# A change to a kernel

A Trainium2 kernel in raw Bass. Each change is traced through the code before it is run; then its result is given, and at the end why.

## The kernel

This version passes the check below. Parts that the changes do not touch are left out, as marked.

~~~python
from contextlib import ExitStack
import concourse.bass as bass
from concourse import mybir
P = 128
F32 = mybir.dt.float32
BF16 = mybir.dt.bfloat16
ALU = mybir.AluOpType
ACT = mybir.ActivationFunctionType
AX = mybir.AxisListType
LN_EPS = 1e-5
RMS_EPS = 1e-6
QUANT_EPS = 1e-6
N_HEADS = 4
EXP_LN = "natural_log_exp_and_others"
# ... lines 15 to 21 stand in the diff
    STATE = d["m0_Alog"].shape[2]
    HALVES = d["m0_Alog"].shape[0]
    FFN_H = d["gateT"].shape[1]
    FB = (FFN_H + P - 1) // P
    FFN_ROWS = [min(P, FFN_H - P * j) for j in range(FB)]
    MH = d["fcT"].shape[1] // P
    E = d["w1"].shape[0]
    MOE_H = d["w2"].shape[1]
    MB = MOE_H // P
    QB = T // P
# ... lines 32 to 37 stand in the diff
        def sb(name, shape, dt=F32):
            return ctx.enter_context(nc.sbuf_tensor(name, shape, dt))
        bank = ctx.enter_context(nc.psum_tensor("bank", [P, 8, T], F32))
        sems = {}
# ... lines 42 to 47 left out
        ident = sb("ident", [P, P])
        center = sb("center", [P, P])
        mean_d = sb("mean_d", [P, P])
        mean_h = sb("mean_h", [P, P])
# ... lines 52 to 59 stand in the diff
        one_col = sb("one_col", [P, 1])
        M = []
        for m in range(2):
            M.append(dict(
# ... lines 64 to 75 left out
        wgate = sb("wgate", [P, FFN_H])
        wup = sb("wup", [P, FFN_H])
        wdown = sb("wdown", [P, FB, D])
        fc = sb("fc", [P, MH * P])
        proj = sb("proj", [P, MH, D])
        lnw = sb("lnw", [P, MH])
        lnb = sb("lnb", [P, MH])
# ... lines 83 to 89 stand in the diff
        xl = sb("xl", [P, T])
        xn = [sb(f"xn{m}", [P, PAD + T]) for m in range(2)]
        rstd_m = sb("rstd_m", [P, T])
        xs = sb("xs", [P, HALVES, T])
# ... lines 94 to 98 left out
        delta = sb("delta", [P, HALVES, T])
        du = sb("du", [P, HALVES, T])
        yd = du
        dbu = sb("dbu", [P, 2, HALVES, T])
        hst = sb("hst", [P, 2, HALVES, T])
        sp_abs, sp_max = hst[:, 0], hst[:, 1]
        hc = sb("hc", [P, 4, HALVES, T])
        csb = sb("csb", [P, 2, T])
        winx = [hst[:, 0, 0, 0:HALVES * P], hst[:, 1, 0, 0:HALVES * P]]
        xkeep = sb("xkeep", [P, T])
        h0 = sb("h0", [P, T])
        nrm = sb("nrm", [P, T])
# ... lines 111 to 119 left out
        gs = sb("gs", [P, 4, T])
        gc = sb("gc", [P, 4, T])
        prob, probT = gs, gc
        x1 = sb("x1", [P, T])
# ... lines 124 to 142 stand in the diff
        MBANK, DBANK = 0, 6
        GROUPS, n = [], 0
        while n < STATE:
            size = 2 if n % PAIR_EVERY == 0 and n + 1 < STATE else 1
            GROUPS.append(tuple(range(n, n + size)))
            n += size
        GROUP_OF = [g for g, group in enumerate(GROUPS) for _ in group]
        PAIRS_UP_TO = [sum(len(x) == 2 for x in GROUPS[:g + 1]) for g in range(len(GROUPS))]
# ... lines 151 to 157 stand in the diff
                ("conv", 2), ("z", 2), ("xs", 2), ("zs", 2), ("proj", 1), ("dtrows", 1),
                ("hi", 1), ("rest", 1), ("mid", 1), ("midcopy", 1), ("lo", 1), ("dtp", 2),
                ("spabs", 2), ("spmax", 2), ("spexp", 1), ("spln", 1), ("delta", 1), ("du", 1),
# ... lines 161 to 166 left out
                ("attT", 1), ("o_mm", 1), ("h1", 1),
                ("gate_mm", FB), ("up_mm", FB), ("gs", FB), ("gu", FB), ("down_mm", 1),
# ... lines 169 to 182 stand in the diff
        def seq(t, k):
            return t[:, k, :] if isinstance(k, int) else t[:, bass.ds(k, 1), :].rearrange("p o t -> p (o t)")
        early, late = [], []
        early += [(dst[:], d[key]) for dst, key in ((center, "center"), (mean_d, "mean_d"), (norm_m, "norm_m"))]
        for m in range(2):
# ... lines 188 to 193 left out
            early.append((M[m]["wdt"][:], d[f"m{m}_dtT"]))
            early.append((M[m]["db"][:], d[f"m{m}_db"]))
            early.append((M[m]["A"][:], d[f"m{m}_Alog"].rearrange("h p n -> p h n")))
            early.append((M[m]["dskip"][:], d[f"m{m}_D"]))
# ... lines 198 to 210 stand in the diff
        @block.sync
        def _(sp):
            def load_x(k):
                sp.dma_start(xin[:], d["xT"][bass.ds(k, 1), :, :].rearrange("o p t -> (o p) t")) \
                    .then_inc(sems["x_loaded"], 16)
            load_x(0)
            for dst, src in early:
# ... lines 218 to 231 stand in the diff
                if step == 3:
                    pool.wait_ge(sems["ffn_res"], nth(k, "ffn_res"))
                    pool.tensor_tensor(x1[:], nrm[:], xkeep[:], ALU.add).then_inc(sems["x1"], 1)
            def mamba(c, side):
                for step in range(HEAD):
                    side(step)
                for n in range(STATE):
# ... lines 239 to 243 left out
                    pool.tensor_tensor(hc[:, n % 4], hst[:, n % 2],
                                       csb[:, n % 2:n % 2 + 1, :].to_broadcast([P, HALVES, T]),
                                       ALU.mult).then_inc(sems["hc"], 1)
                    if len(GROUPS[GROUP_OF[n]]) == 2 and GROUPS[GROUP_OF[n]][1] == n:
                        pool.wait_ge(sems["hc"], nth(c, "hc", n + 1))
                        pool.tensor_tensor(hc[:, (n - 1) % 4], hc[:, (n - 1) % 4], hc[:, n % 4], ALU.add) \
                            .then_inc(sems["pair"], 1)
            mamba(0, lambda step: None)
            with pool.Fori(1, SEQS) as k:
                mamba(2 * k - 1, lambda step: ff_side(k - 1, step))
# ... lines 254 to 259 stand in the diff
            act.wait_ge(sems["early_loaded"], 16 * len(early))
            for m in range(2):
                act.activation(M[m]["A"][:], M[m]["A"][:], ACT.Exp).then_inc(sems["setup_act"], 1)
            act.wait_ge(sems["setup_dve"], 1)
            def inverse_root(norm, i, var_bank, eps, tile):
                act.wait_ge(sems[norm + "_var"], nth(i, norm + "_var"))
                act.activation(tile[:], bank[:, var_bank, :], ACT.Ln, bias=eps[:]).then_inc(sems[norm + "_logged"], 1)
                act.wait_ge(sems[norm + "_logged"], nth(i, norm + "_logged"))
                act.activation(tile[:], tile[:], ACT.Exp, scale=-0.5).then_inc(sems[norm + "_rstd"], 1)
            def head_norm(c, m, k):
                act.wait_ge(sems["ln_centered"], nth(c, "ln_centered"))
                act.activation(rstd_m[:], bank[:, 0, :], ACT.Square).then_inc(sems["ln_squared"], 1)
                inverse_root("ln", c, 1, eps_ln, rstd_m)
                if m == 0:
                    act.wait_ge(sems["ln_done"], nth(c, "ln_done"))
                    act.activation(rstd_m[:], xl[:], ACT.Square).then_inc(sems["rms_squared"], 1)
                    inverse_root("rms", k, 1, eps_rms, rstd_m)
            def head_silu(c, m, follows):
                for h in range(HALVES):
# ... lines 279 to 281 left out
                    act.activation(xs[:, h], bank[:, 2 + h, :], ACT.Silu, bias=M[m]["cb"][:, h:h + 1]) \
                        .then_inc(sems["xs"], 1)
# ... lines 284 to 289 left out
            def mamba(c, m, side, follower=None):
# ... lines 291 to 313 left out
                act.wait_ge(sems["delta"], nth(c, "delta"))
                act.wait_ge(sems["spmax"], nth(c, "spmax", 2))
                for n in range(STATE):
                    for h in range(HALVES):
                        if n >= 1:
                            act.wait_ge(sems["scan"], nth(c, "scan", 2 * n - 1 + h))
                        act.activation(bank[:, 2 + h, :], delta[:, h], ACT.Exp,
                                       scale=w["A"][:, h, n:n + 1]).then_inc(sems["dA"], 1)
                    act.wait_ge(sems["cbc"], nth(c, "cbc", n + 1))
                    if n >= 2:
                        act.wait_ge(sems["hc"], nth(c, "hc", n - 1))
# ... lines 325 to 329 left out
            def attention_side(k, step):
                if step == 0:
                    act.wait_ge(sems["res"], nth(side_res(k), "res"))
                    act.activation(rstd_d[:], h0[:], ACT.Square).then_inc(sems["dn_squared"], 1)
                    act.activation(xkeep[:], xin[:], ACT.Copy).then_inc(sems["xkeep"], 1)
# ... lines 335 to 343 left out
                if 0 <= i < TILES:
# ... lines 345 to 349 left out
                    act.activation(prob[:, i % 2, 0:keys], bank[:, DBANK + i % 2, 0:keys], ACT.Exp,
                                   bias=nmax[:, i:i + 1], accum_out=psums[:, j, h:h + 1]) \
# ... lines 352 to 369 left out
            def ff_side(k, step):
# ... lines 371 to 378 left out
                            .then_inc(sems["gs"], 1)
# ... lines 380 to 385 left out
                if step == 8:
                    for j in range(MH):
                        act.wait_ge(sems["fc_mm"], nth(k, "fc_mm", j + 1))
                        act.activation(gs[:, j], bank[:, DBANK + j % 2, :], ACT.Gelu).then_inc(sems["gelu"], 1)
                    act.preload_act_table_set(EXP_LN)
                if step == 12:
                    act.wait_ge(sems["gcen"], nth(k, "gcen"))
                    act.activation(gs[:], gc[:], ACT.Square).then_inc(sems["dn_squared"], 1)
# ... lines 394 to 410 left out
            slot_pair(SEQS - 1, True)
            for step in range(SIDE_STEPS):
                ff_side(SEQS - 1, step)
# ... lines 414 to 439 stand in the diff
            dve.memset(eps_rms[:], RMS_EPS)
            dve.memset(ones[:], 1.0)
# ... lines 442 to 445 left out
            for m in range(2):
# ... lines 447 to 449 left out
                dve.tensor_tensor(w["cw"][:], w["cw"][:], winx[m].unsqueeze(1).to_broadcast([P, TAPS, HALVES * P]),
                                  ALU.mult).then_inc(sems["folded"], 1)
            def ternary_weights():
                dve.wait_ge(sems["late_loaded"], 16 * len(late))
                last = [1]
                def step_done(ins):
                    ins.then_inc(sems["setup_dve"], 1)
                    last[0] += 1
                    dve.wait_ge(sems["setup_dve"], last[0])
# ... lines 459 to 475 left out
                dve.wait_ge(sems["ln_rstd"], nth(c, "ln_rstd"))
                dve.tensor_tensor(xl[:] if m == 0 else xn[1][:, PAD:], bank[:, 0, :], rstd_m[:], ALU.mult) \
                    .then_inc(sems["ln_done"], 1)
# ... lines 479 to 483 left out
            def mamba(c, m, k, side, follower=None):
# ... lines 485 to 503 left out
                dve.tensor_tensor(delta[:], sp_max, sp_abs, ALU.add).then_inc(sems["delta"], 1)
                dve.wait_ge(sems["delta"], nth(c, "delta"))
                dve.tensor_tensor(du[:], delta[:], xs[:], ALU.mult).then_inc(sems["du"], 1)
                side(4)
                side(5)
                dve.wait_ge(sems["du"], nth(c, "du"))
# ... lines 510 to 522 left out
                        dve.wait_ge(sems["hc"], nth(c, "hc", n - 1))
# ... lines 524 to 539 left out
                dst, res = (h0[:], xl[:]) if m == 0 else (seq(x3, k), x2[:])
                dve.tensor_tensor(dst, bank[:, 1, :], res, ALU.add).then_inc(sems["res"], 1)
# ... lines 542 to 565 left out
            def ff_side(k, step):
# ... lines 567 to 572 left out
                        dve.wait_ge(sems["gs"], nth(k, "gs", j + 1))
# ... lines 574 to 582 left out
                if step == 11:
                    dve.wait_ge(sems["gmean"], nth(k, "gmean"))
                    dve.tensor_tensor(gc[:], gs[:], bank[:, DBANK:DBANK + 1, :].to_broadcast([P, MH, T]),
                                      ALU.subtract).then_inc(sems["gcen"], 1)
                if step == 15:
                    dve.wait_ge(sems["pj_mm"], nth(k, "pj_mm"))
                    dve.wait_ge(sems["dn_rstd"], nth(4 * k + 3, "dn_rstd"))
                    dve.tensor_tensor(h1[:], bank[:, DBANK, :], rstd_d[:], ALU.mult).then_inc(sems["pj_scaled"], 1)
# ... lines 591 to 605 left out
            with dve.Fori(1, SEQS - 1) as k:
                slot_pair(k, False)
            slot_pair(SEQS - 1, True)
            for step in range(SIDE_STEPS):
# ... lines 610 to 656 stand in the diff
                return pe.matmul(dst, lhsT, rhs, start=start, stop=stop)
            def ternary_weights():
                pe.wait_ge(sems["setup_dve"], 3)
                pe.wait_ge(sems["res"], 1)
                mm(bank[:, 0, 0:2], ones[:], absr[:]).then_inc(sems["setup_pe"], 1)
                pe.wait_ge(sems["setup_dve"], SETUP_DONE[0] - 1)
                for j in range(MH):
                    last = mm(bank[:, 0, 2:3], proj[:, j, :], lnb[:, j:j + 1], j == 0, j == MH - 1)
                last.then_inc(sems["setup_pe"], 1)
                pe.wait_ge(sems["setup_dve"], SETUP_DONE[0])
            def variance(norm, i, dst_bank, tile):
                pe.wait_ge(sems[norm + "_squared"], nth(i, norm + "_squared"))
                mm(bank[:, dst_bank, :], mean_d[:], tile[:]).then_inc(sems[norm + "_var"], 1)
            def head_norm(c, m, k):
                if m == 0:
                    pe.wait_ge(sems["x_loaded"], nth(k, "x_loaded", 16))
                else:
                    pe.wait_ge(sems["x2"], nth(k, "x2"))
                mm(bank[:, 0, :], center[:], (xin if m == 0 else x2)[:]).then_inc(sems["ln_centered"], 1)
                variance("ln", c, 1, rstd_m)
            def head_conv(c, m, k, follows):
# ... lines 678 to 681 left out
                    pe.wait_ge(sems["ln_done"], nth(c, "ln_done"))
                for h in range(HALVES):
                    for tap in range(TAPS):
                        last = mm(bank[:, 2 + h, :], M[m]["cw"][:, tap, P * h:P * h + P], xn[m][:, tap:tap + T],
# ... lines 686 to 691 left out
            def mamba(c, m, k, side, late_side, follower=None):
# ... lines 693 to 698 left out
                for h in range(HALVES):
                    pe.wait_ge(sems["xs"], nth(c, "xs", h + 1))
                    last = mm(bank[0:rows, 0, :], w["wx"][:, h, :], xs[:, h], h == 0, h == HALVES - 1)
# ... lines 702 to 721 left out
                def accumulate(g):
                    first = GROUPS[g][0]
                    if len(GROUPS[g]) == 2:
                        pe.wait_ge(sems["pair"], nth(c, "pair", PAIRS_UP_TO[g]))
                    else:
                        pe.wait_ge(sems["hc"], nth(c, "hc", first + 1))
                    for h in range(HALVES):
                        last = mm(bank[:, 4 + h, :], ident[:], hc[:, first % 4, h], g == 0, g == len(GROUPS) - 1)
# ... lines 730 to 774 left out
            def attention_late(k, step):
# ... lines 776 to 794 left out
                if step == SIDE_STEPS - 1:
                    pe.wait_ge(sems["att"], nth(k, "att"))
                    for j in range(QB):
                        last = pe.transpose(bank[:, DBANK, P * j:P * j + P], att[:, j, :], ident[:])
# ... lines 799 to 801 left out
            def ff_side(k, step):
# ... lines 803 to 808 left out
                            pe.wait_ge(sems["gs"], nth(k, "gs", j - 1))
# ... lines 810 to 814 left out
                            pe.wait_ge(sems["gs"], nth(k, "gs", j + 2))
# ... lines 816 to 819 left out
                if step == 3:
                    for j, rows in enumerate(FFN_ROWS):
                        pe.wait_ge(sems["gu"], nth(k, "gu", max(j + 1, 2)))
                        last = mm(bank[:, DBANK, :], wdown[0:rows, j, :], gc[0:rows, j], j == 0, j == FB - 1)
# ... lines 824 to 837 left out
                if step == 10:
                    pe.wait_ge(sems["gelu"], nth(k, "gelu", MH))
                    for j in range(MH):
                        last = mm(bank[:, DBANK, :], mean_h[:], gs[:, j], j == 0, j == MH - 1)
                    last.then_inc(sems["gmean"], 1)
                if step == 13:
                    pe.wait_ge(sems["dn_squared"], nth(4 * k + 3, "dn_squared"))
                    for j in range(MH):
                        last = mm(bank[:, DBANK + 1, :], mean_h[:], gs[:, j], j == 0, j == MH - 1)
                    last.then_inc(sems["dn_var"], 1)
                if step == 14:
                    for j in range(MH):
                        last = mm(bank[:, DBANK, :], projw[:, j, :], gc[:, j], j == 0, j == MH - 1)
                    last.then_inc(sems["pj_mm"], 1)
# ... lines 852 to 870 left out
            for step in range(SIDE_STEPS):
                ff_side(SEQS - 1, step)
            pe.wait_ge(sems["res"], nth(2 * SEQS - 2, "res"))
            head_norm(2 * SEQS - 1, 1, SEQS - 1)
# ... lines 875 to 914 stand in the diff
    from concourse import mybir
    from concourse.bass_utils import run_bass_kernel_spmd
    a = {k: np.asarray(v) for k, v in a.items()}
    x = a["L0_attn_x"]
    SEQS, T, D = x.shape
    f32 = np.float32
    half_cols = lambda v: v.reshape(2, 128).T
    STATE, E, QB, BCR = 16, 8, T // 128, 32
    xp = a["L0_attn_x_proj_w"]
    eye = np.eye(128, dtype=f32)
    pick = np.zeros((3 * BCR, BCR, 128), f32)
# ... lines 926 to 934 stand in the diff
    put = {
        "xT": x.transpose(0, 2, 1),
# ... lines 937 to 944 stand in the diff
        "m0_cb": half_cols(a["L0_attn_conv_b"]), "m0_wx": xp.T, "m0_dtT": a["L0_attn_dt_w"].T,
        "m0_db": half_cols(a["L0_attn_dt_b"]), "m0_Alog": a["L0_attn_A_log"].reshape(2, 128, STATE),
# ... lines 947 to 959 left out
    for name in ("pick", "ident16", "causal"):
        put[name] = put[name].astype(ml_dtypes.bfloat16)
    nc = bacc.Bacc("TRN2", target_bir_lowering=False, num_devices=1)
    arrays, dram = {}, {}
    for name, v in put.items():
# ... lines 965 to 971 stand in the diff
~~~

## The check

Each version is built for the chip and then run in the instruction-level simulator with its race detector on. The run must end, and the outputs must be finite and agree with the reference within bounds. A version can fail by a data race, a semaphore race, a deadlock, NaN or inf, wrong values, a read of memory that it has not written, or a refusal by the build. The simulator fills memory that was never written with NaN and refuses most reads of bytes that still belong to an earlier tile.

## Change 1, to the kernel above

~~~diff
--- before.py
+++ after.py
@@ -15,7 +15,7 @@
 PAIR_EVERY = 3
 PER = {}
 SETUP_DONE = []
-def build(nc, d, out):
+def build(nc, d, sorted_rows, out):
     SEQS, D, T = d["xT"].shape
     TAPS = d["m0_cw"].shape[0]
     PAD = TAPS - 1
@@ -32,6 +32,10 @@
     HD = D // N_HEADS
     SCALE = float(HD) ** -0.5
     BCR = 2 * STATE
+    G = SEQS * QB
+    NT = d["blank"].shape[0] // P
+    ROW = d["blank"].shape[1]
+    MEAN, RSTD, PROB, TOKEN = D, D + 1, D + 2, D + 3
     DTR = {0: 1, 1: d["m1_dtT"].shape[0]}
     assert D == P and T == 512 and HALVES == 2
     with ExitStack() as ctx:
@@ -52,8 +56,12 @@
         ones = sb("ones", [P, P])
         causal = sb("causal", [P, P], BF16)
         pick = sb("pick", [3 * BCR, BCR, P], BF16)
-        eminus = sb("eminus", [P, QB, E])
-        rowpick = sb("rowpick", [E, E, P])
+        eminus = sb("eminus", [P, E])
+        token_id = sb("token_id", [P, G])
+        earlier = sb("earlier", [P, P])
+        new_expert = sb("new_expert", [P, E, G])
+        tile_starts = sb("tile_starts", [P, G])
+        tile_id = sb("tile_id", [P, NT])
         ident16 = sb("ident16", [P, P], BF16)
         eps_ln = sb("eps_ln", [P, 1])
         eps_rms = sb("eps_rms", [P, 1])
@@ -83,7 +91,7 @@
         projw = sb("projw", [P, MH, D])
         projb = sb("projb", [P, 1])
         router = sb("router", [P, E])
-        router_b = sb("router_b", [1, E])
+        router_b = sb("router_b", [P, E])
         w1 = sb("w1", [P, E, 2 * MOE_H])
         w2 = sb("w2", [P, E, MB, D])
         xin = sb("xin", [P, T])
@@ -124,19 +132,34 @@
         att = x1[:].rearrange("p (j n) -> p j n", j=QB)
         x2 = sb("x2", [P, T])
         x3 = sb("x3", [P, SEQS, T])
-        n3 = nrm
-        lg = sb("lg", [P, QB, E])
-        lmax = sb("lmax", [P, QB])
-        le = sb("le", [P, QB, E])
-        lsum = sb("lsum", [P, QB])
-        lprob = sb("lprob", [P, QB])
-        eqm = sb("eqm", [P, QB, E])
-        cand = sb("cand", [P, QB, E])
-        first = sb("first", [P, QB])
-        onehot = sb("onehot", [P, QB, E])
-        gate = sb("gate", [P, QB, E])
-        gateT = sb("gateT", [E, T])
-        gbc, es, eg, ey = hst[:, 0], hst[:, 1], delta, du
+        router_c = sb("router_c", [P, E])
+        stats = sb("stats", [P, G, 6])
+        meanvar = sb("meanvar", [P, G, 2])
+        lg = sb("lg", [P, G, E])
+        lmax = sb("lmax", [P, G])
+        le = sb("le", [P, G, E])
+        lsum = sb("lsum", [P, G])
+        cand = sb("cand", [P, G, E])
+        first = sb("first", [P, G])
+        onehot = sb("onehot", [P, E, G])
+        upto = sb("upto", [P, E, G])
+        place = sb("place", [P, E, G])
+        starts = sb("starts", [P, E, G])
+        tiles_of = sb("tiles_of", [P, E])
+        tiles_upto = sb("tiles_upto", [P, E])
+        tiles_before = sb("tiles_before", [P, E])
+        row_f = sb("row_f", [P, G])
+        row_of = sb("row_of", [P, G], mybir.dt.uint32)
+        past = sb("past", [P, NT, E])
+        expert_f = sb("expert_f", [P, NT])
+        expert_of = sb("expert_of", [P, NT], mybir.dt.int32)
+        target = sb("target", [P, 2], mybir.dt.uint32)
+        trows = hc[:].rearrange("p a h t -> p (a h t)")[:, 0:G * ROW].rearrange("p (g w) -> p g w", w=ROW)
+        srows = hc[:].rearrange("p a h t -> p (a h t)")[:, 0:NT * ROW].rearrange("p (g w) -> p g w", w=ROW)
+        nrow = gs[:, 0, 0:2 * D].rearrange("p (s n) -> p s n", s=2)
+        xT = gs[:, 1, 0:2 * P].rearrange("p (s n) -> p s n", s=2)
+        orow = gs[:, 2, 0:2 * D].rearrange("p (s n) -> p s n", s=2)
+        es, ey, eyT = delta, du, xs
         absr = sb("absr", [P, 2])
         thr = sb("thr", [P, 4])
         qtmp, qtmp2 = x1, x2
@@ -151,7 +174,7 @@
         TILES = N_HEADS * QB
         for name, per in (
                 ("early_loaded", 0), ("late_loaded", 0), ("folded", 0), ("setup_dve", 0), ("setup_act", 0), ("setup_pe", 0),
-                ("x_loaded", 16), ("out_stored", 16), ("xkeep", 1), ("outs_ready", 1),
+                ("x_loaded", 16), ("out_stored", 16), ("xkeep", 1),
                 ("ln_centered", 1), ("ln_squared", 1), ("ln_var", 1), ("ln_logged", 1), ("ln_rstd", 1), ("ln_done", 1),
                 ("rms_squared", 1), ("rms_var", 1), ("rms_logged", 1), ("rms_rstd", 1), ("rms_done", 1),
                 ("dn_squared", 1), ("dn_var", 1), ("dn_logged", 1), ("dn_rstd", 1), ("dn_done", 1), ("dn_centered", 1),
@@ -169,14 +192,18 @@
                 ("ffn_res", 1), ("x1", 1),
                 ("fc_mm", MH), ("gelu", MH), ("gmean", 1), ("gcen", 1), ("pj_mm", 1), ("pj_scaled", 1),
                 ("x2", 1),
-                ("logit_mm", 1), ("lmax", 1), ("lsub", 1), ("lexp", 1), ("lsum", 1), ("lprob", 1),
-                ("eqm", 1), ("cand", 1), ("first", 1), ("onehot", 1), ("gate", 1), ("gateT_mm", 1),
-                ("gateT", 1), ("gbc_mm", E), ("gbc", E), ("ea_mm", E * MB), ("eg_mm", E * MB),
-                ("es", E * MB), ("eg", E * MB), ("ey", E * MB), ("ew2", E * MB)):
+("router_mm", 1), ("router_c", 1), ("xrow_mm", SEQS), ("xrow", SEQS), ("logit_mm", 1), ("stats", G),
+                ("meanvar", G), ("mlog", 1), ("rstd", 1), ("lscaled", 1), ("lbiased", 1), ("lmax", 1), ("lsub", 1),
+                ("lexp", 1), ("lsum", 1), ("eqm", 1), ("cand", 1), ("first", 1), ("onehot", 1), ("count_mm", 1),
+                ("route", 0), ("rows_made", 0), ("row_of", 1), ("experts", 1), ("scattered", 16), ("blanked", 16),
+                ("srows_first", 16), ("srows_rest", 16),
+                ("nrow", 1), ("xT_mm", 1), ("xT", 1), ("ea_mm", 1), ("eg_mm", 1), ("es", 1), ("ey", 1),
+                ("eyT_mm", 1), ("eyT", 1), ("down_e", 1), ("target", 1), ("orow", 1)):
             PER[name] = per
             sems[name] = ctx.enter_context(nc.semaphore(name))
         def nth(i, name, k=1):
             return i * PER[name] + k
+        FIRST_TILES = 4
         HEAD = 6
         SIDE_STEPS = HEAD + STATE
         TILE0 = 3
@@ -198,13 +225,15 @@
             early.append((M[m]["wo"][:], d[f"m{m}_wo"].rearrange("(h p) n -> p h n", p=P)))
         early += [(pick[:], d["pick"]), (ident[:], d["ident"])]
         late += [(dst[:], d[key]) for dst, key in (
-            (mean_h, "mean_h"), (causal, "causal"), (ident16, "ident16"), (eminus, "eminus"), (rowpick, "rowpick"),
+            (mean_h, "mean_h"), (causal, "causal"), (ident16, "ident16"), (eminus, "eminus"), (token_id, "token_id"),
+            (earlier, "earlier"), (new_expert, "new_expert"), (tile_starts, "tile_starts"), (tile_id, "tile_id"),
             (norm_a, "norm_a"), (norm_f, "norm_f"), (wq, "qT"), (wk, "kT"), (wv, "vT"), (wo, "oT"),
-            (wgate, "gateT"), (wup, "upT"), (fc, "fcT"), (router, "router"), (router_b, "router_b"),
+            (wgate, "gateT"), (wup, "upT"), (fc, "fcT"), (router, "router"),
             (lnw, "lnw"), (lnb, "lnb"))]
         for j, rows in enumerate(FFN_ROWS):
             late.append((wdown[0:rows, j, :], d["downT"][P * j:P * j + rows, :]))
         late.append((proj[:], d["projT"].rearrange("(j p) n -> p j n", p=P)))
+        late.append((router_b[:], d["router_b"].to_broadcast([P, E])))
         late.append((w1[:], d["w1"].rearrange("e p n -> p e n")))
         late.append((w2[:], d["w2"].rearrange("e (j p) n -> p e j n", p=P)))
         block = ctx.enter_context(nc.Block())
@@ -218,14 +247,14 @@
                 sp.dma_start(dst, src).then_inc(sems["early_loaded"], 16)
             for dst, src in late:
                 sp.dma_start(dst, src).then_inc(sems["late_loaded"], 16)
+            sp.dma_start(sorted_rows, d["blank"]).then_inc(sems["blanked"], 16)
             with sp.Fori(1, SEQS) as k:
                 sp.wait_ge(sems["xkeep"], nth(k - 1, "xkeep"))
                 load_x(k)
-            with sp.Fori(0, SEQS) as b:
-                sp.wait_ge(sems["outs_ready"], nth(b, "outs_ready"))
-                sp.dma_start(out[bass.ds(b, 1), :, :].rearrange("o p t -> (o p) t"), seq(x3, b)) \
-                    .then_inc(sems["out_stored"], 16)
-            sp.wait_ge(sems["out_stored"], 16 * SEQS)
+            sp.wait_ge(sems["scattered"], nth(0, "scattered", 16 * G))
+            by_tile = sorted_rows.rearrange("(i p) w -> p i w", p=P)
+            sp.dma_start(srows[:, 0:FIRST_TILES, :], by_tile[:, 0:FIRST_TILES, :]).then_inc(sems["srows_first"], 16)
+            sp.dma_start(srows[:, FIRST_TILES:, :], by_tile[:, FIRST_TILES:, :]).then_inc(sems["srows_rest"], 16)
         @block.gpsimd
         def _(pool):
             def ff_side(k, step):
@@ -254,6 +283,17 @@
                 mamba(2 * k, lambda step: None)
             ff_side(SEQS - 1, 3)
             mamba(2 * SEQS - 1, lambda step: None)
+            pool.wait_ge(sems["blanked"], 16)
+            pool.wait_ge(sems["rows_made"], 5)
+            pool.wait_ge(sems["row_of"], 1)
+            for g in range(G):
+                pool.indirect_dma_start(sorted_rows, bass.IndirectOffsetOnAxis(row_of[:, g:g + 1], 0),
+                                        trows[:, g, :], None).then_inc(sems["scattered"], 16)
+            for i in range(NT):
+                pool.wait_ge(sems["orow"], nth(i, "orow"))
+                pool.indirect_dma_start(out, bass.IndirectOffsetOnAxis(target[:, i % 2:i % 2 + 1], 0),
+                                        orow[:, i % 2, :], None).then_inc(sems["out_stored"], 16)
+            pool.wait_ge(sems["out_stored"], 16 * NT)
         @block.scalar
         def _(act):
             act.preload_act_table_set(EXP_LN)
@@ -414,26 +454,50 @@
             head_norm(2 * SEQS - 1, 1, SEQS - 1)
             head_silu(2 * SEQS - 1, 1, True)
             mamba(2 * SEQS - 1, 1, lambda step: None)
-            with act.Fori(0, SEQS) as b:
-                act.preload_act_table_set(EXP_LN)
-                act.wait_ge(sems["ln_centered"], nth(b + 2 * SEQS, "ln_centered"))
-                act.activation(rstd_m[:], bank[:, 0, :], ACT.Square).then_inc(sems["ln_squared"], 1)
-                inverse_root("ln", b + 2 * SEQS, 1, eps_ln, rstd_m)
-                act.wait_ge(sems["lsub"], nth(b, "lsub"))
-                act.activation(le[:], lg[:], ACT.Exp).then_inc(sems["lexp"], 1)
-                act.wait_ge(sems["gateT_mm"], nth(b, "gateT_mm"))
-                act.activation(gateT[:], bank[0:E, 0, :], ACT.Copy).then_inc(sems["gateT"], 1)
-                for e in range(E):
-                    act.wait_ge(sems["gbc_mm"], nth(b, "gbc_mm", e + 1))
-                    if e >= 2:
-                        act.wait_ge(sems["ey"], nth(b, "ey", MB * (e - 1)))
-                    act.activation(gbc[:, e % 2], bank[:, 0, :], ACT.Copy).then_inc(sems["gbc"], 1)
-                    for j in range(MB):
-                        i = e * MB + j
-                        act.wait_ge(sems["ea_mm"], nth(b, "ea_mm", i + 1))
-                        if i >= 2:
-                            act.wait_ge(sems["eg"], nth(b, "eg", i - 1))
-                        act.activation(es[:, i % 2], bank[:, 2 + i % 2, :], ACT.Silu).then_inc(sems["es"], 1)
+            act.preload_act_table_set(EXP_LN)
+            act.wait_ge(sems["router_mm"], 1)
+            act.activation(router_c[:], bank[:, 4, 0:E], ACT.Copy).then_inc(sems["router_c"], 1)
+            act.wait_ge(sems["res"], nth(2 * SEQS - 1, "res"))
+            for b in range(SEQS):
+                act.wait_ge(sems["xrow_mm"], nth(0, "xrow_mm", b + 1))
+                act.activation(trows[:, QB * b:QB * b + QB, 0:D], bank[:, b, :].rearrange("p (j n) -> p j n", n=D),
+                               ACT.Copy).then_inc(sems["xrow"], 1)
+            act.wait_ge(sems["meanvar"], nth(0, "meanvar", G))
+            act.activation(trows[:, :, RSTD], meanvar[:, :, 1], ACT.Ln, bias=eps_ln[:]).then_inc(sems["mlog"], 1)
+            act.wait_ge(sems["mlog"], 1)
+            act.activation(trows[:, :, RSTD], trows[:, :, RSTD], ACT.Exp, scale=-0.5).then_inc(sems["rstd"], 1)
+            act.wait_ge(sems["lsub"], 1)
+            act.activation(le[:], lg[:], ACT.Exp).then_inc(sems["lexp"], 1)
+            def turned(i, s):
+                act.wait_ge(sems["xT_mm"], nth(i, "xT_mm"))
+                act.activation(xT[:, s], bank[:, 0, 0:P], ACT.Copy).then_inc(sems["xT"], 1)
+            def silu_of(i, s, reused):
+                act.wait_ge(sems["ea_mm"], nth(i, "ea_mm"))
+                if reused:
+                    act.wait_ge(sems["ey"], nth(i - 2, "ey"))
+                act.activation(es[:, s], bank[:, 1 + s, :], ACT.Silu).then_inc(sems["es"], 1)
+            def hidden_turned(i, s, reused):
+                act.wait_ge(sems["eyT_mm"], nth(i, "eyT_mm"))
+                if reused:
+                    act.wait_ge(sems["down_e"], nth(i - 2, "down_e"))
+                act.activation(eyT[:, s], bank[:, 5, :], ACT.Copy).then_inc(sems["eyT"], 1)
+            turned(0, 0)
+            for i in range(2):
+                silu_of(i, i, False)
+                turned(i + 1, 1 - i)
+                if i >= 1:
+                    hidden_turned(0, 0, False)
+            with act.Fori(1, NT // 2 - 1) as pair:
+                for s in range(2):
+                    silu_of(2 * pair + s, s, True)
+                    turned(2 * pair + s + 1, 1 - s)
+                    hidden_turned(2 * pair + s - 1, 1 - s, True)
+            for i in range(NT - 2, NT + 1):
+                if i < NT:
+                    silu_of(i, i % 2, True)
+                if i + 1 < NT:
+                    turned(i + 1, (i + 1) % 2)
+                hidden_turned(i - 1, (i - 1) % 2, True)
         @block.vector
         def _(dve):
             dve.memset(eps_ln[:], LN_EPS)
@@ -610,47 +674,114 @@
                 ff_side(SEQS - 1, step)
             head_ln(2 * SEQS - 1, 1)
             mamba(2 * SEQS - 1, 1, SEQS - 1, lambda step: None)
-            with dve.Fori(0, SEQS) as b:
-                dve.wait_ge(sems["ln_rstd"], nth(b + 2 * SEQS, "ln_rstd"))
-                dve.tensor_tensor(n3[:], bank[:, 0, :], rstd_m[:], ALU.mult).then_inc(sems["ln_done"], 1)
-                dve.wait_ge(sems["logit_mm"], nth(b, "logit_mm"))
-                logits = bank[:, 2, 0:QB * E].rearrange("p (j e) -> p j e", e=E)
-                dve.tensor_reduce(lmax[:], logits, AX.X, ALU.max).then_inc(sems["lmax"], 1)
-                dve.wait_ge(sems["lmax"], nth(b, "lmax"))
-                dve.tensor_tensor(lg[:], logits, lmax[:].unsqueeze(2).to_broadcast([P, QB, E]),
-                                  ALU.subtract).then_inc(sems["lsub"], 1)
-                dve.wait_ge(sems["lsub"], nth(b, "lsub"))
-                dve.tensor_scalar(eqm[:], lg[:], 0.0, None, ALU.is_ge).then_inc(sems["eqm"], 1)
-                dve.wait_ge(sems["eqm"], nth(b, "eqm"))
-                dve.tensor_tensor(cand[:], eqm[:], eminus[:], ALU.mult).then_inc(sems["cand"], 1)
-                dve.wait_ge(sems["cand"], nth(b, "cand"))
-                dve.tensor_reduce(first[:], cand[:], AX.X, ALU.min).then_inc(sems["first"], 1)
-                dve.wait_ge(sems["first"], nth(b, "first"))
-                dve.tensor_tensor(onehot[:], eminus[:], first[:].unsqueeze(2).to_broadcast([P, QB, E]),
-                                  ALU.is_equal).then_inc(sems["onehot"], 1)
-                dve.wait_ge(sems["lexp"], nth(b, "lexp"))
-                dve.tensor_reduce(lsum[:], le[:], AX.X, ALU.add).then_inc(sems["lsum"], 1)
-                dve.wait_ge(sems["lsum"], nth(b, "lsum"))
-                dve.reciprocal(lprob[:], lsum[:]).then_inc(sems["lprob"], 1)
-                dve.wait_ge(sems["lprob"], nth(b, "lprob"))
-                dve.wait_ge(sems["onehot"], nth(b, "onehot"))
-                dve.tensor_tensor(gate[:], onehot[:], lprob[:].unsqueeze(2).to_broadcast([P, QB, E]),
-                                  ALU.mult).then_inc(sems["gate"], 1)
-                for e in range(E):
-                    for j in range(MB):
-                        i = e * MB + j
-                        dve.wait_ge(sems["es"], nth(b, "es", i + 1))
-                        dve.wait_ge(sems["eg_mm"], nth(b, "eg_mm", i + 1))
-                        dve.tensor_tensor(eg[:, i % 2], es[:, i % 2], bank[:, 4 + i % 2, :], ALU.mult) \
-                            .then_inc(sems["eg"], 1)
-                        dve.wait_ge(sems["eg"], nth(b, "eg", i + 1))
-                        dve.wait_ge(sems["gbc"], nth(b, "gbc", e + 1))
-                        if i >= 2:
-                            dve.wait_ge(sems["ew2"], nth(b, "ew2", i - 1))
-                        dve.tensor_tensor(ey[:, i % 2], eg[:, i % 2], gbc[:, e % 2], ALU.mult) \
-                            .then_inc(sems["ey"], 1)
-                dve.wait_ge(sems["ew2"], nth(b, "ew2", E * MB))
-                dve.tensor_tensor(seq(x3, b), bank[:, 6, :], seq(x3, b), ALU.add).then_inc(sems["outs_ready"], 1)
+            for g in range(G):
+                if g % QB == 0:
+                    dve.wait_ge(sems["xrow"], nth(0, "xrow", g // QB + 1))
+                dve.bn_stats(stats[:, g, :], trows[:, g, 0:D]).then_inc(sems["stats"], 1)
+            for g in range(G):
+                dve.wait_ge(sems["stats"], nth(0, "stats", g + 1))
+                dve.bn_aggr(meanvar[:, g, :], stats[:, g, :]).then_inc(sems["meanvar"], 1)
+            dve.tensor_copy(trows[:, :, TOKEN], token_id[:]).then_inc(sems["rows_made"], 1)
+            dve.wait_ge(sems["meanvar"], nth(0, "meanvar", G))
+            dve.tensor_copy(trows[:, :, MEAN], meanvar[:, :, 0]).then_inc(sems["rows_made"], 1)
+            dve.wait_ge(sems["logit_mm"], 1)
+            dve.wait_ge(sems["rstd"], 1)
+            logits = bank[:, 4, 0:G * E].rearrange("p (g e) -> p g e", e=E)
+            dve.tensor_tensor(lg[:], logits, trows[:, :, RSTD:RSTD + 1].to_broadcast([P, G, E]), ALU.mult) \
+                .then_inc(sems["lscaled"], 1)
+            dve.wait_ge(sems["lscaled"], 1)
+            dve.tensor_tensor(lg[:], lg[:], router_b[:].unsqueeze(1).to_broadcast([P, G, E]), ALU.add) \
+                .then_inc(sems["lbiased"], 1)
+            dve.wait_ge(sems["lbiased"], 1)
+            dve.tensor_reduce(lmax[:], lg[:], AX.X, ALU.max).then_inc(sems["lmax"], 1)
+            dve.wait_ge(sems["lmax"], 1)
+            dve.tensor_tensor(lg[:], lg[:], lmax[:].unsqueeze(2).to_broadcast([P, G, E]),
+                              ALU.subtract).then_inc(sems["lsub"], 1)
+            dve.wait_ge(sems["lsub"], 1)
+            dve.scalar_tensor_tensor(cand[:], lg[:], 0.0, eminus[:].unsqueeze(1).to_broadcast([P, G, E]),
+                                     ALU.is_ge, ALU.mult).then_inc(sems["cand"], 1)
+            dve.wait_ge(sems["cand"], 1)
+            dve.tensor_reduce(first[:], cand[:], AX.X, ALU.min).then_inc(sems["first"], 1)
+            dve.wait_ge(sems["first"], 1)
+            dve.tensor_tensor(onehot[:], eminus[:].unsqueeze(2).to_broadcast([P, E, G]),
+                              first[:].unsqueeze(1).to_broadcast([P, E, G]), ALU.is_equal).then_inc(sems["onehot"], 1)
+            dve.wait_ge(sems["lexp"], 1)
+            dve.tensor_reduce(lsum[:], le[:], AX.X, ALU.add).then_inc(sems["lsum"], 1)
+            dve.wait_ge(sems["lsum"], 1)
+            dve.reciprocal(trows[:, :, PROB], lsum[:]).then_inc(sems["rows_made"], 1)
+            step = [0]
+            def routed(ins):
+                ins.then_inc(sems["route"], 1)
+                step[0] += 1
+                dve.wait_ge(sems["route"], step[0])
+            flat = lambda t: t[:].rearrange("p e g -> p (e g)")
+            ranks = bank[:, 5, 0:E * G].rearrange("p (e g) -> p e g", g=G)
+            totals = bank[:, 6, 0:E * G].rearrange("p (e g) -> p e g", g=G)
+            dve.wait_ge(sems["count_mm"], 1)
+            routed(dve.tensor_tensor_scan(flat(upto), flat(new_expert), bank[:, 6, 0:E * G], 0.0, ALU.mult, ALU.add))
+            dve.tensor_tensor(place[:], upto[:], totals, ALU.subtract).then_inc(sems["rows_made"], 1)
+            routed(dve.tensor_tensor(starts[:], upto[:, :, G - 1:G].to_broadcast([P, E, G]),
+                                     tile_starts[:].unsqueeze(1).to_broadcast([P, E, G]), ALU.is_gt))
+            dve.wait_ge(sems["rows_made"], 4)
+            dve.tensor_tensor(place[:], place[:], ranks, ALU.add).then_inc(sems["rows_made"], 1)
+            routed(dve.tensor_reduce(tiles_of[:], starts[:], AX.X, ALU.add))
+            routed(dve.tensor_tensor_scan(tiles_upto[:], ones[:, 0:E], tiles_of[:], 0.0, ALU.mult, ALU.add))
+            dve.tensor_tensor(past[:], tiles_upto[:].unsqueeze(1).to_broadcast([P, NT, E]),
+                              tile_id[:].unsqueeze(2).to_broadcast([P, NT, E]), ALU.is_le).then_inc(sems["route"], 1)
+            routed(dve.tensor_tensor(tiles_before[:], tiles_upto[:], tiles_of[:], ALU.subtract))
+            step[0] += 1
+            dve.wait_ge(sems["route"], step[0])
+            dve.wait_ge(sems["rows_made"], 5)
+            routed(dve.scalar_tensor_tensor(place[:], tiles_before[:].unsqueeze(2).to_broadcast([P, E, G]), float(P),
+                                            place[:], ALU.mult, ALU.add))
+            routed(dve.tensor_tensor(place[:], place[:], onehot[:], ALU.mult))
+            routed(dve.tensor_reduce(row_f[:], place[:].rearrange("p e g -> p g e"), AX.X, ALU.add))
+            dve.tensor_copy(row_of[:], row_f[:]).then_inc(sems["row_of"], 1)
+            routed(dve.tensor_reduce(expert_f[:], past[:], AX.X, ALU.add))
+            dve.tensor_scalar(expert_of[:], expert_f[:], float(E - 1), None, ALU.min).then_inc(sems["experts"], 1)
+            def normalized(i, s, reused, index):
+                if reused:
+                    dve.wait_ge(sems["xT_mm"], nth(i - 2, "xT_mm"))
+                dve.tensor_scalar(nrow[:, s], index(0, D), index(MEAN, MEAN + 1), index(RSTD, RSTD + 1),
+                                  ALU.subtract, ALU.mult).then_inc(sems["nrow"], 1)
+            def gated(i, s, reused):
+                dve.wait_ge(sems["es"], nth(i, "es"))
+                dve.wait_ge(sems["eg_mm"], nth(i, "eg_mm"))
+                if reused:
+                    dve.wait_ge(sems["eyT_mm"], nth(i - 2, "eyT_mm"))
+                dve.tensor_tensor(ey[:, s], es[:, s], bank[:, 3 + s, :], ALU.mult).then_inc(sems["ey"], 1)
+            def finished(i, s, reused, index):
+                if reused:
+                    dve.wait_ge(sems["out_stored"], nth(i - 2, "out_stored", 16))
+                dve.tensor_scalar(target[:, s:s + 1], index(TOKEN, TOKEN + 1), 0.0, None, ALU.add) \
+                    .then_inc(sems["target"], 1)
+                dve.wait_ge(sems["down_e"], nth(i, "down_e"))
+                dve.scalar_tensor_tensor(orow[:, s], bank[:, 6 + s, 0:D], index(PROB, PROB + 1), index(0, D),
+                                         ALU.mult, ALU.add).then_inc(sems["orow"], 1)
+            def of_tile(i):
+                if isinstance(i, int):
+                    return lambda a, b: srows[:, i, a:b]
+                return lambda a, b: srows[:, bass.ds(i, 1), a:b].rearrange("p o w -> p (o w)")
+            dve.wait_ge(sems["srows_first"], 16)
+            for i in range(2):
+                normalized(i, i, False, of_tile(i))
+            for i in range(2):
+                gated(i, i, False)
+                normalized(i + 2, i, True, of_tile(i + 2))
+            dve.wait_ge(sems["srows_rest"], 16)
+            for i in range(2, 4):
+                gated(i, i - 2, True)
+                normalized(i + 2, i - 2, True, of_tile(i + 2))
+                finished(i - 2, i - 2, False, of_tile(i - 2))
+            with dve.Fori(2, NT // 2 - 1) as pair:
+                for s in range(2):
+                    gated(2 * pair + s, s, True)
+                    normalized(2 * pair + s + 2, s, True, of_tile(2 * pair + s + 2))
+                    finished(2 * pair + s - 2, s, True, of_tile(2 * pair + s - 2))
+            for i in range(NT - 2, NT + 2):
+                if i < NT:
+                    gated(i, i % 2, True)
+                finished(i - 2, i % 2, True, of_tile(i - 2))
         @block.tensor
         def _(pe):
             def mm(dst, lhsT, rhs, start=True, stop=True):
@@ -875,40 +1006,75 @@
             head_conv(2 * SEQS - 1, 1, SEQS - 1, True)
             mamba(2 * SEQS - 1, 1, SEQS - 1, nothing, nothing)
             pe.wait_ge(sems["res"], nth(2 * SEQS - 1, "res"))
-            with pe.Fori(0, SEQS) as b:
-                mm(bank[:, 0, :], center[:], seq(x3, b)).then_inc(sems["ln_centered"], 1)
-                variance("ln", b + 2 * SEQS, 1, rstd_m)
-                pe.wait_ge(sems["ln_done"], nth(b + 2 * SEQS, "ln_done"))
+            mm(bank[:, 4, 0:E], center[:], router[:]).then_inc(sems["router_mm"], 1)
+            for b in range(SEQS):
                 for j in range(QB):
-                    mm(bank[:, 2, E * j:E * j + E], n3[:, P * j:P * j + P], router[:], True, False)
-                    last = mm(bank[:, 2, E * j:E * j + E], ones[0:1, :], router_b[:], False, True)
-                last.then_inc(sems["logit_mm"], 1)
-                pe.wait_ge(sems["gate"], nth(b, "gate"))
-                for j in range(QB):
-                    last = pe.transpose(bank[0:E, 0, P * j:P * j + P], gate[:, j, :], ident[:])
-                last.then_inc(sems["gateT_mm"], 1)
-                pe.wait_ge(sems["gateT"], nth(b, "gateT"))
-                def down(i):
-                    pe.wait_ge(sems["ey"], nth(b, "ey", i + 1))
-                    mm(bank[:, 6, :], w2[:, i // MB, i % MB, :], ey[:, i % 2], i == 0, i == E * MB - 1) \
-                        .then_inc(sems["ew2"], 1)
-                for e in range(E):
-                    if e >= 1:
-                        pe.wait_ge(sems["gbc"], nth(b, "gbc", e))
-                    mm(bank[:, 0, :], rowpick[:, e, :], gateT[:]).then_inc(sems["gbc_mm"], 1)
-                    for j in range(MB):
-                        i = e * MB + j
-                        if i >= 2:
-                            pe.wait_ge(sems["eg"], nth(b, "eg", i - 1))
-                        mm(bank[:, 2 + i % 2, :], w1[:, e, P * j:P * j + P], n3[:]) \
-                            .then_inc(sems["ea_mm"], 1)
-                        mm(bank[:, 4 + i % 2, :], w1[:, e, MOE_H + P * j:MOE_H + P * j + P], n3[:]) \
-                            .then_inc(sems["eg_mm"], 1)
-                        if i >= 2:
-                            down(i - 2)
-                down(E * MB - 2)
-                down(E * MB - 1)
-                pe.wait_ge(sems["outs_ready"], nth(b, "outs_ready"))
+                    last = pe.transpose(bank[:, b, P * j:P * j + P], x3[:, b, P * j:P * j + P], ident[:])
+                last.then_inc(sems["xrow_mm"], 1)
+            pe.wait_ge(sems["router_c"], 1)
+            for g in range(G):
+                last = mm(bank[:, 4, E * g:E * g + E], x3[:, g // QB, P * (g % QB):P * (g % QB) + P], router_c[:])
+            last.then_inc(sems["logit_mm"], 1)
+            pe.wait_ge(sems["onehot"], 1)
+            mm(bank[:, 5, 0:E * G], earlier[:], onehot[:].rearrange("p e g -> p (e g)"))
+            mm(bank[:, 6, 0:E * G], ones[:], onehot[:].rearrange("p e g -> p (e g)")).then_inc(sems["count_mm"], 1)
+            def turn(i, s):
+                pe.wait_ge(sems["nrow"], nth(i, "nrow"))
+                pe.transpose(bank[:, 0, 0:P], nrow[:, s], ident[:]).then_inc(sems["xT_mm"], 1)
+            def expert(i):
+                return nc.values_load(expert_of[0:1, i:i + 1] if isinstance(i, int) else expert_of[0:1, bass.ds(i, 1)],
+                                      engines=[mybir.EngineType.PE], min_val=0, max_val=E - 1,
+                                      skip_runtime_bounds_check_because="clamped to the last expert on the chip")
+            def up(i, s, reused):
+                e = expert(i)
+                of_expert = w1[:, bass.ds(e, 1), :].rearrange("p o n -> p (o n)")
+                pe.wait_ge(sems["xT"], nth(i, "xT"))
+                if reused:
+                    pe.wait_ge(sems["es"], nth(i - 2, "es"))
+                mm(bank[:, 1 + s, :], xT[:, s], of_expert[:, 0:MOE_H]).then_inc(sems["ea_mm"], 1)
+                if reused:
+                    pe.wait_ge(sems["ey"], nth(i - 2, "ey"))
+                mm(bank[:, 3 + s, :], xT[:, s], of_expert[:, MOE_H:]).then_inc(sems["eg_mm"], 1)
+            def turn_hidden(i, s):
+                pe.wait_ge(sems["ey"], nth(i, "ey"))
+                if not (isinstance(i, int) and i == 0):
+                    pe.wait_ge(sems["eyT"], nth(i - 1, "eyT"))
+                for j in range(MB):
+                    last = pe.transpose(bank[:, 5, P * j:P * j + P], ey[:, s, P * j:P * j + P], ident[:])
+                last.then_inc(sems["eyT_mm"], 1)
+            def down(i, s, reused):
+                e = expert(i)
+                of_expert = w2[:, bass.ds(e, 1), :, :].rearrange("p o j n -> p (o j) n")
+                pe.wait_ge(sems["eyT"], nth(i, "eyT"))
+                if reused:
+                    pe.wait_ge(sems["orow"], nth(i - 2, "orow"))
+                for j in range(MB):
+                    last = mm(bank[:, 6 + s, 0:D], eyT[:, s, P * j:P * j + P], of_expert[:, j, :], j == 0, j == MB - 1)
+                last.then_inc(sems["down_e"], 1)
+            pe.wait_ge(sems["experts"], 1)
+            turn(0, 0)
+            for i in range(4):
+                up(i, i % 2, i >= 2)
+                turn(i + 1, 1 - i % 2)
+                if i >= 1:
+                    turn_hidden(i - 1, 1 - i % 2)
+                if i >= 2:
+                    down(i - 2, i % 2, False)
+            with pe.Fori(2, NT // 2 - 1) as pair:
+                for s in range(2):
+                    i = 2 * pair + s
+                    up(i, s, True)
+                    turn(i + 1, 1 - s)
+                    turn_hidden(i - 1, 1 - s)
+                    down(i - 2, s, True)
+            for i in range(NT - 2, NT + 2):
+                if i < NT:
+                    up(i, i % 2, True)
+                if i + 1 < NT:
+                    turn(i + 1, (i + 1) % 2)
+                if i - 1 < NT:
+                    turn_hidden(i - 1, (i - 1) % 2)
+                down(i - 2, i % 2, True)
 def kernel(**a):
     import numpy as np
     import concourse.bacc as bacc
@@ -926,9 +1092,11 @@
     for part in range(3):
         for n in range(BCR):
             pick[part * BCR + n, n, :] = 1
-    rowpick = np.zeros((E, E, 128), f32)
-    for e in range(E):
-        rowpick[e, e, :] = 1
+    TOKENS = SEQS * T
+    G = TOKENS // 128
+    NT = G + E + (G + E) % 2
+    blank = np.zeros((NT * 128, D + 4), f32)
+    blank[:, -1] = TOKENS + np.arange(NT * 128)
     heads = np.repeat(np.arange(2), 2)
     def per_head(w):
         return w.reshape(2, 32, D)[heads].reshape(128, D).T
@@ -937,8 +1105,13 @@
         "ident": eye, "ident16": eye, "center": eye - f32(1 / 128), "mean_d": np.full((128, 128), 1 / 128, f32),
         "mean_h": np.full((128, 128), 1 / 512, f32),
         "causal": np.triu(np.full((128, 128), -1e30, f32), 1),
-        "pick": pick, "rowpick": rowpick,
-        "eminus": np.broadcast_to(np.arange(E, dtype=f32) - E, (128, QB, E)),
+        "pick": pick, "blank": blank,
+        "eminus": np.broadcast_to(np.arange(E, dtype=f32) - E, (128, E)),
+        "token_id": np.arange(TOKENS, dtype=f32).reshape(G, 128).T,
+        "earlier": np.triu(np.ones((128, 128), f32), 1),
+        "new_expert": np.broadcast_to((np.arange(G) > 0).astype(f32), (128, E, G)),
+        "tile_starts": np.broadcast_to(128 * np.arange(G, dtype=f32), (128, G)),
+        "tile_id": np.broadcast_to(np.arange(NT, dtype=f32), (128, NT)),
         "norm_m": a["L0_attn_norm_m_w"][:, None], "norm_a": a["L0_attn_norm_attn_w"][:, None],
         "norm_f": a["L0_attn_norm_ffn_w"][:, None],
         "m0_win": a["L0_attn_in_proj_w"].T, "m0_cw": a["L0_attn_conv_w"][:, 0, :].T,
@@ -965,7 +1138,8 @@
         v = np.ascontiguousarray(v)
         arrays["in_" + name] = v
         dram[name] = nc.dram_tensor("in_" + name, v.shape, mybir.dt.from_np(v.dtype), kind="ExternalInput").ap()
-    out = nc.dram_tensor("out_xT", (SEQS, D, T), mybir.dt.float32, kind="ExternalOutput").ap()
-    build(nc, dram, out)
+    out = nc.dram_tensor("out_rows", (TOKENS + NT * 128, D), mybir.dt.float32, kind="ExternalOutput").ap()
+    sorted_rows = nc.dram_tensor("sorted_rows", (NT * 128, D + 4), mybir.dt.float32).ap()
+    build(nc, dram, sorted_rows, out)
     r = run_bass_kernel_spmd(nc, [arrays], core_ids=[0])
-    return r.results[0]["out_xT"].transpose(0, 2, 1)
+    return r.results[0]["out_rows"][0:TOKENS].reshape(SEQS, T, D)
~~~

### Trace

1. Hunks in order.
 - `build` gains `sorted_rows`; new constants G, NT, ROW, MEAN..TOKEN.
 - SBUF constants: `rowpick` goes; `token_id`, `earlier`, `new_expert`, `tile_starts`, `tile_id` come; `router_b` becomes [P, E].
 - Routing tiles are replaced; `trows` and `srows` alias `hc`; `nrow`, `xT`, `orow` alias `gs`; `es`, `ey`, `eyT` alias `delta`, `du`, `xs`.
 - Semaphore table: `outs_ready` goes, routing and tile-pipeline names come.
 - sync: blank copy to DRAM, two `srows` loads. gpsimd: G scatters to `sorted_rows`, NT scatters to `out`.
 - scalar, vector, tensor: per-sequence MoE replaced by routing, then a pipeline over NT tiles, banks 0 to 7.
 - host: new constants, `out_rows`, `sorted_rows`, sliced return.

2. Sizes. `bank[:, b, :]` for b in SEQS beside router use of bank 4 suggests SEQS = 4, though the shape is not printed. Then G = 16, NT = 24, ROW = 132. `hc` holds 4·2·512 = 4096 floats; `trows` needs 2112, `srows` 3168. Both fit. MOE_H must equal 512 for `mm(bank[:, 1 + s, :], ...)`; its value is not printed. Removed `rowpick` (4 KiB) and `gateT` (2 KiB) roughly pay for the additions.

3. Does `trows` overwrite `hc` while it is still read? ACT runs `act.wait_ge(sems["res"], nth(2 * SEQS - 1, "res"))` before the first write, and `res` follows the PE accumulation over `hc`. DVE writes TOKEN after an `xrow` wait. `srows` lands only after `scattered` reaches 16·G, the full total, so no partial count can satisfy it. The scatters follow `blanked` ≥ 16, which orders them behind the blank copy.

4. Row contents at the scatter. `rows_made` counts TOKEN 1, MEAN 2, PROB 3, place-subtract 4, place-add 5. DVE waits 4 before the add; Pool waits 5 and `row_of`. RSTD comes from ACT, and DVE waited `rstd` before `lscaled`, so it is in the chain.

5. Routing arithmetic. `upto` restarts where `new_expert` is 0 (g = 0), so it is the inclusive count per expert. `upto - totals` is the exclusive count, and strict-upper `earlier` as lhsT adds earlier partitions. `starts` counts 128·g < count, the ceiling. `past` counts experts with `tiles_upto <= tile`. At most G + 7 = 23 tiles are used and the spare is clamped to E-1. Blank rows have mean, rstd and prob 0 and unique targets TOKENS + r, all inside `out_rows`. Every real token is written once.

6. Router algebra. `router_c` is center times router, applied to raw x3, scaled by rstd, then biased; this equals the old normalized logits. PSUM operands: `lg`, `place`, `gated` and `finished` each take one PSUM tensor and one SBUF tensor. Legal on VectorE.

7. Bank reuse in routing. Bank 4: `router_mm`, ACT copies, PE waits `router_c`, then logits. Banks 5 and 6 are read before `experts`, on which PE waits before `turn(0, 0)`. Closed by `pe.wait_ge(sems["experts"], 1)`.

8. Pipeline trips. PE static i = 0..3 gives up 0..3, turn 1..4, hidden 0..2, down 0..1. The loop runs pair 2..10, i = 4..21: up 4..21, turn 5..22, hidden 3..20, down 2..19. The tail i = 22..25 gives up 22, 23, turn 23, hidden 21..23, down 20..23. ACT: silu 0, 1, then 2..21, then 22, 23; hidden 0, then 1..20, then 21..23. At hidden(1) the wait is `nth(-1, "down_e")` = 0, met at once, rightly since slot 1 is fresh. DVE: gated 0..3, 4..21, 22, 23; normalized to 23; finished 0, 1, then 2..19, then 20..23. The counts agree.

9. Slots. Bank 0: `turn(i+1)` follows `up(i)`, which waited `xT(i)`. Bank 1+s waits `es(i-2)`, bank 3+s waits `ey(i-2)`, bank 5 waits `eyT(i-1)`, bank 6+s waits `orow(i-2)`. `nrow` waits `xT_mm(i-2)`. `xT` slot: `xT_mm(i+1)` comes after the matmuls of `up(i-1)` on PE, and matmuls complete in program order. `ey` waits `eyT_mm(i-2)` and `eyT` waits `down_e(i-2)`.

10. Deadlock? In trip i PE needs `ey(i-1)` and `eyT(i-2)`, both from trip i-1 of DVE and ACT; `finished(i-2)` needs `down_e(i-2)` from PE trip i, and `gated(i+1)` comes after it. No cycle appears.

11. Early tiles: `srows_first` covers tiles 0..3 and `normalized` reads up to 3 before `srows_rest`. Each load has its own semaphore, so 16 means one definite DMA.

12. Now `target` and `orow` against the output scatter. Pool per tile: `pool.wait_ge(sems["orow"], nth(i, "orow"))`, then the scatter `.then_inc(sems["out_stored"], 16)`, with no wait between scatters. DVE reuse: `dve.wait_ge(sems["out_stored"], nth(i - 2, "out_stored", 16))`. For finished(2) the value is 16, meant as scatter 0 done.

13. Which scatters may be in flight then? orow(0) and orow(1) have been incremented, so Pool may have issued scatters 0 and 1. Both feed `out_stored`. The Trainium skill's DMA page says the 16 engines each post +1 independently, that nothing orders DMAs across engines, and that with two DMAs in flight on one semaphore an earlier threshold can pass on the later DMA's increments. So 16 can be, say, 12 from scatter 0 and 4 from scatter 1.

14. Does another line force scatter 0 to finish first? At trip j the wait is 16(j-1), while scatter j-1 may already be issued because `orow(j-1)` was signalled. Pool waits on `out_stored` only at the end, for 16·NT. DVE has no other tie to scatter completion. Nothing closes it: the reuse of `target[:, s]` and `orow[:, s]` also rests on this ambiguous count. Middle trip j = 10: the wait is 144, with scatters 0..9 possibly issued, up to 160 increments.

15. Other DMA counts: `x_loaded` waits trail `xkeep`, so one load is in flight; `early_loaded`, `late_loaded` and `scattered` wait for totals. The ambiguous intermediate threshold is new with `out_stored`. `target` is written before `orow` on the DVE queue, a strict FIFO; Pool waits only for `orow`.

16. Weighing: routing, pipeline counts and bank handoffs hold on the printed lines. The open fault is the intermediate `out_stored` wait, which increments of two concurrent scatters can meet; a race detector should name it as a semaphore race, ahead of the resulting overwrite of `orow`. The doubt is whether the checker treats scatters on one Pool queue as finishing in order, in which case the version would pass.

Verdict before the run: it fails with a semaphore race (chance of passing: 37 in 100).

### Result

The version failed with a semaphore race.

~~~text
SemaphoreRace: DVE (I-6571) waits for semaphore $107 out_stored >= 16, which can be met by Pool (I-652) (incremented it to 16) and also by Pool (I-656) (incremented it to 32): on hardware the wait may pass after either.
~~~

## Trying a fix

Steps 12 to 14 found it: DVE (I-6571) is the wait of `finished(2)`, `out_stored` >= 16, and Pool I-652 and I-656 are scatters 0 and 1. Each slot needs its own count, used by `finished` and Pool's closing wait.

~~~diff
--- before.py
+++ after.py
@@ -175,5 +175,5 @@
         for name, per in (
                 ("early_loaded", 0), ("late_loaded", 0), ("folded", 0), ("setup_dve", 0), ("setup_act", 0), ("setup_pe", 0),
-                ("x_loaded", 16), ("out_stored", 16), ("xkeep", 1),
+                ("x_loaded", 16), ("out_stored0", 8), ("out_stored1", 8), ("xkeep", 1),
                 ("ln_centered", 1), ("ln_squared", 1), ("ln_var", 1), ("ln_logged", 1), ("ln_rstd", 1), ("ln_done", 1),
                 ("rms_squared", 1), ("rms_var", 1), ("rms_logged", 1), ("rms_rstd", 1), ("rms_done", 1),
@@ -293,6 +293,7 @@
                 pool.wait_ge(sems["orow"], nth(i, "orow"))
                 pool.indirect_dma_start(out, bass.IndirectOffsetOnAxis(target[:, i % 2:i % 2 + 1], 0),
-                                        orow[:, i % 2, :], None).then_inc(sems["out_stored"], 16)
-            pool.wait_ge(sems["out_stored"], 16 * NT)
+                                        orow[:, i % 2, :], None).then_inc(sems[f"out_stored{i % 2}"], 16)
+            for s in range(2):
+                pool.wait_ge(sems[f"out_stored{s}"], 8 * NT)
         @block.scalar
         def _(act):
@@ -753,5 +754,5 @@
             def finished(i, s, reused, index):
                 if reused:
-                    dve.wait_ge(sems["out_stored"], nth(i - 2, "out_stored", 16))
+                    dve.wait_ge(sems[f"out_stored{s}"], nth(i - s, f"out_stored{s}", 0))
                 dve.tensor_scalar(target[:, s:s + 1], index(TOKEN, TOKEN + 1), 0.0, None, ALU.add) \
                     .then_inc(sems["target"], 1)
~~~

For tile i the slot's i - s earlier tiles hold (i - s) / 2 scatters, so the wait is 8 * (i - s): 16 at tiles 2 and 3. Scatter i follows `orow` of tile i, hence that wait, so no uncounted increment can meet it. NT is even, giving 8 * NT at the end. One more semaphore is needed. The remaining risk is a hidden fault, such as unordered scatters into one DRAM tensor. Chance of passing: 77 in 100.

The patched version passed the check.

The pass confirms that one count per slot, 8 * (i - s) in `finished` and 8 * NT at the end, removes the race; the patched version was not run on a chip. Before tile i its slot has had (i - s) / 2 tiles, not i - s, with one scatter each; the waits of 8 * (i - s) are right. The patch cures the fault: from tile 2 on, each scatter follows DVE's wait for the previous scatter of its slot. Scatters on the two slots may still overlap, and nothing of the change is given up. The feared conflict between scatters into one DRAM tensor was not reported.

## Why change 1 failed

The Trainium skill's DMA page gives the rule: a DMA's 16 increments come from engines that finish independently, so two DMAs in flight on one semaphore make an intermediate threshold ambiguous. Before the change the stores read separate slices of `x3`, and only the total, `16 * SEQS`, was awaited.

A chip could be harmed: `orow[:, 0]` could be overwritten while scatter 0 still reads it (not run).

The trace in hindsight. The real cause was reached. Steps 12 to 14 decided it, and their figures of 144 against 160 at j = 10 recount correctly. Step 2 took SEQS = 4 from the banks used and left MOE_H unprinted, so the numbers in step 8 rest on that guess. The result settles step 16's doubt: in judging this wait, the checker does not take the increments of two scatters on one Pool queue as landing in order. The patched version keeps the routing, bank handoffs and pipeline of steps 3 to 11, so the simulator found no fault there.

To carry over. When a double-buffered slot fed to DMAs is reused after an intermediate semaphore count, check whether the next slot's DMA can already be incrementing that same semaphore. Such a count is safe with one semaphore per in-flight slot, with a wait for the total, or when the next DMA on that semaphore is issued only after the wait or after the counted DMAs have completed.
